# A change to a kernel

A Trainium2 kernel in Tile. Each change is traced through the code before it is run; then its result is given, and at the end why.

## The reference

~~~python
import numpy as np
import jax
import jax.numpy as jnp
def _softmax(x, axis=-1):
    return jax.nn.softmax(x, axis=axis)
def _gelu(x):
    return jax.nn.gelu(x, approximate=True)
def _silu(x):
    return jax.nn.silu(x)
def _sigmoid(x):
    return jax.nn.sigmoid(x)
def _layernorm(x, axis=-1, eps=1e-5):
    m = jnp.mean(x, axis=axis, keepdims=True)
    v = jnp.var(x, axis=axis, keepdims=True)
    return (x - m) / jnp.sqrt(v + eps)
def _scatter_add(tgt, idx, src, axis=0):
    return tgt.at[idx].add(src)
def _segment_sum(src, seg, n):
    return jax.ops.segment_sum(src, seg, n)
kernel_name = 'mk_adj_preln_d2_adj_512_031b8b'
def setup_inputs(seed: int = 0):
    np.random.seed(seed)
    _w = jnp.asarray
    def _rec_inputs():
        import jax
        import jax.numpy as jnp
        _gk = jax.random.key(seed)
        x = -8.776e-05 + 1 * jax.random.normal(jax.random.fold_in(_gk, 1), (3327, 512), jnp.float32)
        _w = (1.0 + jnp.arange(3327, dtype=jnp.float32)) ** -0.5
        _w = _w / _w.mean()
        _pij = jnp.clip(0.00240457 * _w[:, None] * _w[None, :], 0.0, 1.0)
        _a = jax.random.uniform(jax.random.fold_in(_gk, 2), (3327, 3327)) < _pij
        _a = jnp.logical_or(_a, jnp.eye(3327, dtype=bool))
        _af = _a.astype(jnp.float32)
        _af = _af * jax.random.uniform(jax.random.fold_in(_gk, 3), (3327, 3327), jnp.float32, 0.05, 1)
        adj = _af
        return x, adj
    x, adj = _rec_inputs()
    def _L0_gnn_setup():
        import jax, jax.numpy as jnp
        import numpy as np
        N, NFEAT, NHID = (10000, 512, 128)
        key = jax.random.key(seed)
        k_x, k_adj, k_w1, k_b1, k_w2, k_b2 = jax.random.split(key, 6)
        x = jax.random.normal(k_x, (N, NFEAT), dtype=jnp.float32)
        adj = jax.random.uniform(k_adj, (N, N), dtype=jnp.float32)
        s1 = 1.0 / np.sqrt(NHID)
        s2 = 1.0 / np.sqrt(NFEAT)
        W1 = jax.random.uniform(k_w1, (NFEAT, NHID), minval=-s1, maxval=s1, dtype=jnp.float32)
        b1 = jax.random.uniform(k_b1, (NHID,), minval=-s1, maxval=s1, dtype=jnp.float32)
        W2 = jax.random.uniform(k_w2, (NHID, NFEAT), minval=-s2, maxval=s2, dtype=jnp.float32)
        b2 = jax.random.uniform(k_b2, (NFEAT,), minval=-s2, maxval=s2, dtype=jnp.float32)
        return {'x': x, 'adj': adj, 'W1': W1, 'b1': b1, 'W2': W2, 'b2': b2}
    _L0_gnn_all = _L0_gnn_setup()
    _L0_gnn_in = {k: v for k, v in _L0_gnn_all.items() if k in ('W1', 'b1', 'W2', 'b2', )}
    del _L0_gnn_all
    def _L1_gnn_setup():
        import jax, jax.numpy as jnp
        import numpy as np
        N = 6144
        D_IN = 512
        D_OUT = 512
        DENSITY = 0.005
        key = jax.random.key(seed)
        ks = jax.random.split(key, 12)
        x = jax.random.normal(ks[0], (N, D_IN), dtype=jnp.float32)
        adj_a = (jax.random.uniform(ks[1], (N, N)) < DENSITY).astype(jnp.float32)
        adj_b = (jax.random.uniform(ks[2], (N, N)) < DENSITY).astype(jnp.float32)
        W_sa = jax.random.normal(ks[3], (D_IN, D_OUT), dtype=jnp.float32) * (1.414 / np.sqrt(D_IN + D_OUT))
        a_sa = jax.random.normal(ks[4], (1, 2 * D_OUT), dtype=jnp.float32) * (1.414 / np.sqrt(1 + 2 * D_OUT))
        stdv = 1.0 / np.sqrt(D_OUT)
        W_gcnb = jax.random.uniform(ks[5], (D_IN, D_OUT), minval=-stdv, maxval=stdv, dtype=jnp.float32)
        b_gcnb = jax.random.uniform(ks[6], (D_OUT,), minval=-stdv, maxval=stdv, dtype=jnp.float32)
        s = 1.0 / np.sqrt(2 * D_IN)
        Wa = jax.random.uniform(ks[7], (1, 2 * D_IN), minval=-s, maxval=s, dtype=jnp.float32)
        ba = jax.random.uniform(ks[8], (1,), minval=-s, maxval=s, dtype=jnp.float32)
        Wb = jax.random.uniform(ks[9], (1, 2 * D_IN), minval=-s, maxval=s, dtype=jnp.float32)
        bb = jax.random.uniform(ks[10], (1,), minval=-s, maxval=s, dtype=jnp.float32)
        return {'x': x, 'adj_a': adj_a, 'adj_b': adj_b, 'W_sa': W_sa, 'a_sa': a_sa, 'W_gcnb': W_gcnb, 'b_gcnb': b_gcnb, 'Wa': Wa, 'ba': ba, 'Wb': Wb, 'bb': bb}
    _L1_gnn_all = _L1_gnn_setup()
    _L1_gnn_in = {k: v for k, v in _L1_gnn_all.items() if k in ('W_sa', 'a_sa', 'W_gcnb', 'b_gcnb', 'Wa', 'ba', 'Wb', 'bb', )}
    del _L1_gnn_all
    return {
        "x": x,
        "adj": adj,
        "L0_gnn_W1": _L0_gnn_in["W1"],
        "L0_gnn_b1": _L0_gnn_in["b1"],
        "L0_gnn_W2": _L0_gnn_in["W2"],
        "L0_gnn_b2": _L0_gnn_in["b2"],
        "L1_gnn_W_sa": _L1_gnn_in["W_sa"],
        "L1_gnn_a_sa": _L1_gnn_in["a_sa"],
        "L1_gnn_W_gcnb": _L1_gnn_in["W_gcnb"],
        "L1_gnn_b_gcnb": _L1_gnn_in["b_gcnb"],
        "L1_gnn_Wa": _L1_gnn_in["Wa"],
        "L1_gnn_ba": _L1_gnn_in["ba"],
        "L1_gnn_Wb": _L1_gnn_in["Wb"],
        "L1_gnn_bb": _L1_gnn_in["bb"],
    }
def reference(x, adj, L0_gnn_W1, L0_gnn_b1, L0_gnn_W2, L0_gnn_b2, L1_gnn_W_sa, L1_gnn_a_sa, L1_gnn_W_gcnb, L1_gnn_b_gcnb, L1_gnn_Wa, L1_gnn_ba, L1_gnn_Wb, L1_gnn_bb):
    import jax
    import jax.numpy as jnp
    def _L0_gnn_ref(x, adj, W1, b1, W2, b2):
        import jax, jax.numpy as jnp
        import numpy as np
        N, NFEAT, NHID = (10000, 512, 128)
        h = jax.nn.relu(adj @ (x @ W1) + b1)
        out = adj @ (h @ W2) + b2
        return out
    def _L1_gnn_ref(x, adj_a, adj_b, W_sa, a_sa, W_gcnb, b_gcnb, Wa, ba, Wb, bb):
        import jax, jax.numpy as jnp
        import numpy as np
        N = 6144
        D_IN = 512
        D_OUT = 512
        DENSITY = 0.005
        type_sum_a = adj_a @ x
        type_sum_b = adj_b @ x
        attn_a = jax.nn.sigmoid(jnp.concatenate([type_sum_a, x], axis=1) @ Wa.T + ba)
        attn_b = jax.nn.sigmoid(jnp.concatenate([type_sum_b, x], axis=1) @ Wb.T + bb)
        h = x @ W_sa
        Hd = h.shape[1]
        s_left = h @ a_sa[0, :Hd]
        s_right = h @ a_sa[0, Hd:]
        scores = s_left[:, None] + s_right[None, :]
        e = jnp.where(adj_a != 0, jnp.exp(-jax.nn.leaky_relu(scores, 0.01)), 0.0)
        attn = e / (jnp.sum(e, axis=1, keepdims=True) + 1e-05)
        x_a = attn @ h
        x_b = adj_b @ (x @ W_gcnb) + b_gcnb
        return jax.nn.sigmoid(attn_a * x_a + attn_b * x_b)
    h = jnp.maximum(_layernorm(x, axis=-1), 0.0)
    x = x + _L0_gnn_ref(h, adj, L0_gnn_W1, L0_gnn_b1, L0_gnn_W2, L0_gnn_b2)
    h = jnp.maximum(_layernorm(x, axis=-1), 0.0)
    x = x + _L1_gnn_ref(h, adj, adj, L1_gnn_W_sa, L1_gnn_a_sa, L1_gnn_W_gcnb, L1_gnn_b_gcnb, L1_gnn_Wa, L1_gnn_ba, L1_gnn_Wb, L1_gnn_bb)
    return x
~~~

## The kernel

This version passes the check below. Parts that the changes do not touch are left out, as marked.

~~~python
from contextlib import ExitStack
from itertools import cycle, groupby
import concourse.bass as bass
import concourse.tile as tile
from concourse import mybir
from concourse.masks import make_identity
from concourse._compat import with_exitstack
F32 = mybir.dt.float32
AF = mybir.ActivationFunctionType
ALU = mybir.AluOpType
BF16 = mybir.dt.bfloat16
F16 = mybir.dt.float16
I32 = mybir.dt.int32
AX = mybir.AxisListType
P = 128
CW = 512
GW = 32
NQ = P // GW
HALF = P // 2
ROW = 520
LEAD = 3, 4
EH = 8
X_EARLY, X_LATE, X_LEAD = 5, 7, 4
SEG = 4
WAKE = 14
W_CHUNK, W_FROM = 5, 16
LISTED = 3
LISTS_FROM = 4
LN_EPS = 1e-5
MADE = "dldldld"
PLAN = """
# ... lines 32 to 36 left out
SPACE, QUIET = 1.4, 20.0
STEP = {"d": 0.93, "x": 0.93, "h": 0.93, "s": 1.1, "t": 0.6, "l": 0.5, "e": 0.0}
SUM_EPS = 1e-5
SLOPE = 0.01
LEAST_SCORE = -8872.0
LEAST_LOGIT = -88.0
TOP = 3, 4, 5, 9, 10, 11, 21, 24
OWN = TOP + (1, 6, 7, 8, 12, 13, 14, 15, 17, 18)
def list_rooms(n_blocks):
    rooms = [0, 8, 7, 5, 4, 4, 4, 4, 4] + n_blocks * [3]
    rooms[21] = rooms[24] = 2
    return rooms[:n_blocks]
# ... lines 49 to 66 left out
):
    nc = tc.nc
    NP, D = x.shape
    HID = W1.shape[1]
    NB = NP // P
    KD = D // P
    chunks = [(c0, min(CW, NP - c0)) for c0 in range(0, NP, CW)]
    back = [(c0, CW) for c0 in range(NP - CW, NP % CW - 1, -CW)]
    if NP % CW:
        back.append((0, NP % CW))
    back[-3:-1] = back[-2], back[-3]
    listed_chunks = back[:LISTED]
    ND = listed_chunks[-1][0]
    dense_chunks = [(c0, min(CW, ND - c0)) for c0 in range(0, ND, CW)]
# ... lines 81 to 84 left out
    NG = NP // GW
# ... lines 86 to 88 left out
    NL = 2 * sum(rooms)
    keep = ctx.enter_context(tc.tile_pool(name="keep", bufs=1))
    dram = ctx.enter_context(tc.tile_pool(name="dram", bufs=1, space=bass.MemoryType.DRAM))
    psA = ctx.enter_context(tc.tile_pool(name="psA", bufs=4, space=bass.MemoryType.PSUM))
    psB = ctx.enter_context(tc.tile_pool(name="psB", bufs=4, space=bass.MemoryType.PSUM))
    def bank(pool, name):
        return pool.tile([P, CW], F32, tag="bank", name=name)
    def kept(shape, name, dtype=F32):
        return keep.tile(shape, dtype, tag=name, name=name)
    ident = kept([P, P], "ident")
    make_identity(nc, ident)
    ones = kept([P, 1], "ones")
    nc.vector.memset(ones, 1.0)
# ... lines 102 to 106 left out
    for _ in range(WAKE):
        nc.tensor.matmul(awake[:, :P], ident, ident, start=True, stop=True)
    W_sa_sb = kept([P, KD, D], "W_sa_sb")
    node = [kept([P, 3], f"node{i}") for i in range(NB)]
    s_left = {}
    s_hub = kept([P, P], "s_hub")
    x1_dram = [dram.tile([P, D], F32, tag=f"x1_{i}", name=f"x1_{i}") for i in range(NB)]
    h_dram = dram.tile([NP, ROW], F32, tag="h_rows", name="h_rows")
    g_dram = dram.tile([NP, HID], F32, tag="g_rows", name="g_rows")
    w_dram = dram.tile([2, D], F32, tag="w_scores", name="w_scores")
# ... lines 117 to 119 left out
    ae = [
        kept([P, 2 * (r + extra[i]), 2 * GW], f"ae{i}") if r else None for i, r in enumerate(rooms)
    ]
    def segments(i):
        r = rooms[i] + extra[i]
        n = -(-r // SEG) - (r == SEG + 1)
        cuts = [-(-r * k // n) for k in range(n + 1)]
        return list(zip(cuts, cuts[1:]))
    hubp = ctx.enter_context(tc.tile_pool(name="hubp", bufs=6))
    a_hub = hubp.tile([P, NB, P], F32, tag="a_hub", name="a_hub", bufs=1)
    es_hub = hubp.tile([P, P], F32, tag="es", name="es_hub", bufs=1)
    NR = 12
    GR = 24
    AE_PER = 2
    rows = [
        hubp.tile([P, 2, ROW], F32, tag=f"rows{k}", name=f"rows{k}", bufs=1) for k in range(NR // 2)
    ]
    hrow = [t[:, k, :] for t in rows for k in range(2)]
    def made_row(i):
        return hrow[place[i] % NR]
    for t in rows:
        nc.vector.memset(t[:, :, D:], 0.0)
    def gather(dst, table, rows, last):
        return nc.gpsimd.indirect_dma_start(
            out=dst, out_offset=None, in_=table,
            in_offset=bass.IndirectOffsetOnAxis(ap=rows, axis=0),
            bounds_check=last, oob_is_err=False,
        )
    adj_groups = adjT.rearrange("j (b i) -> (j b) i", i=GW)
    listed, fetched = set(), [0] * NB
    def gather_adj():
        order = []
        for n, (c0, w) in enumerate(back):
            order += range(c0 // P, (c0 + w) // P)[:: 1 if n < LISTED else -1]
        for i in order:
# ... lines 155 to 157 left out
            for k0, k1 in segments(i):
                for q in range(2):
                    for k in range(max(k0, extra[i]), k1):
# ... lines 161 to 164 left out
                        yield gather(
                            ae[i][:, 2 * k0 + q * (k1 - k0) + k - k0, :GW], adj_groups,
                            row_a[:, f : f + 1], NP * NG - 1,
                        )
    def load_own(i, load):
        n = segments(i)[0][1]
        for k in range(extra[i]):
            for h in range(2):
                cols = slice(i * P + h * HALF, i * P + (h + 1) * HALF)
                rows = slice(0, HALF) if k else cols
                load(
                    ae[i][h * HALF : (h + 1) * HALF, k : k + n + 1 : n, :GW],
                    adjT[rows, cols].rearrange("j (q i) -> j q i", i=GW),
                )
    columns = gather_adj()
    def pace(g, matmul):
        tc.add_manual_dep(
            g.ins, matmul.ins.name,
            mybir.DependencyInfo(mybir.DependencyClass.Sync, mybir.DependencyReason.DATA),
            reason="pace",
        )
    def gather_behind(matmul):
        g = next(columns, None)
        if g is not None:
            pace(g, matmul)
    def queued(*insts):
        behind = ExitStack()
        for inst in insts:
            if inst is not None:
                behind.enter_context(tc.issue_after(inst.ins))
        return behind
    def ln_relu(dst, src, pool, name, stats_behind=(), root_behind=(), relu_behind=()):
        stats = pool.tile([P, 6], F32, tag="bn6", name=f"bn_{name}", bufs=3)
        with queued(*stats_behind):
            nc.vector.bn_stats(stats, src)
        ln = pool.tile([P, 5], F32, tag="ln5", name=f"ln_{name}", bufs=3)
# ... lines 201 to 210 left out
    def ln_relu_by_sum(dst, src, ln, meanwhile):
        mean = nc.vector.tensor_scalar(ln[:, 1:2], ln[:, 0:1], -1.0 / D, None, op0=ALU.mult)
        with queued(mean):
            meanwhile()
        nc.scalar.activation(dst, src, AF.Square, bias=ln[:, 1:2], accum_out=ln[:, 2:3])
        nc.scalar.activation(ln[:, 3:4], ln[:, 2:3], AF.Ln, bias=eps, scale=1.0 / D)
        nc.scalar.activation(ln[:, 4:5], ln[:, 3:4], AF.Exp, scale=-0.5)
        nc.vector.tensor_tensor(ln[:, 0:1], ln[:, 1:2], ln[:, 4:5], ALU.mult)
        return nc.scalar.activation(dst, src, AF.Relu, bias=ln[:, 0:1], scale=ln[:, 4:5])
    def masked_exp(e, adj):
        nc.vector.scalar_tensor_tensor(e, e, SLOPE, e, op0=ALU.mult, op1=ALU.max)
        done = nc.scalar.activation(e, e, AF.Exp, scale=-1.0)
        nc.vector.scalar_tensor_tensor(e, adj, 0.0, e, op0=ALU.not_equal, op1=ALU.mult)
        return done
    def scores(e, s_l, s_r):
        nc.vector.tensor_scalar(e, s_l, s_r, LEAST_SCORE, op0=ALU.add, op1=ALU.max)
    with (
        tc.tile_pool(name="l0", bufs=1) as l0,
        tc.tile_pool(name="l0w", bufs=2) as l0w,
        tc.tile_pool(name="adjp", bufs=6) as adjp,
        ExitStack() as scope,
    ):
        first_pass = scope.enter_context(ExitStack())
        l0p = first_pass.enter_context(tc.tile_pool(name="l0p", bufs=2))
        def load_adj(j, c, name, n=1):
            c0, w = c
            t = adjp.tile([P, 2 * CW], F32, tag="adj", name=f"{name}_{c0}_{j}")
            t = t[:, : n * w].rearrange("p (k i) -> p k i", i=w)
            rows = adjT[j * P : (j + n) * P, c0 : c0 + w]
            nc.sync.dma_start(t, rows.rearrange("(k p) i -> p k i", p=P))
            return t
        NU = D // HID
# ... lines 243 to 246 left out
        b1_col = l0.tile([HID, 1], F32, tag="b1_col", name="b1_col")
        b2_row = l0.tile([P, D], F32, tag="b2_row", name="b2_row")
        W2_sb = l0.tile([HID, D], F32, tag="W2_sb", name="W2_sb")
        w_rows = l0.tile([P, 2, D], F32, tag="w_rows", name="w_rows")
        nc.scalar.dma_start(b1_col, b1)
        HUB_LOADS = 5
        def load_hub(k, load):
            rows = slice(k * NB // HUB_LOADS * P, (k + 1) * NB // HUB_LOADS * P)
            load(
                a_hub[:, k * NB // HUB_LOADS : (k + 1) * NB // HUB_LOADS, :],
                adjT[rows, :P].rearrange("(j p) i -> p j i", p=P),
            )
        def load_weights(k, load):
            if k < KD:
                load(W_sa_sb[:, k, :], W_sa[k * P : (k + 1) * P, :])
            elif k == KD:
                load(W2_sb, W2)
        own_order = iter([
            i for c0, w in back for i in range(c0 // P, (c0 + w) // P) if i in OWN
        ])
        def load_behind(added, n, j):
            def load(out, in_):
                pace(nc.scalar.dma_start(out, in_), added)
            if j == 3 and n <= HUB_LOADS:
                load_hub(n - 1, load)
            if j == 13:
                load_weights(n - 1, load)
            if n > 1 and j in (3, 6, 10, 16, 19):
                for i in own_order:
                    load_own(i, load)
                    break
# ... lines 278 to 280 left out
        def load_x(i):
            xs[i] = l0w.tile([P, D], F32, tag="x", name=f"x_{i}", bufs=X_EARLY)
            x_loaded[i] = nc.sync.dma_start(xs[i], x[i * P : (i + 1) * P, :])
        def normalize(i):
            hs[i] = l0w.tile([P, D], F32, tag="h", name=f"h_{i}", bufs=GR // NU)
            with tc.high_priority():
                scaled[i], _ = ln_relu(
                    hs[i], xs.pop(i), l0w, f"a{i}", [scaled.get(i - 2)],
                    [h_turned.get(i - 3), u_made.get(i - 4)],
                    [h_turned.get(i - 2), u_made.get(i - 3)],
                )
        def turn_h(i):
            h = hs.pop(i)
            pt = bank(psB, f"pt_{i}")
            for k in range(KD):
                nc.tensor.transpose(pt[:, k * P : (k + 1) * P], h[:, k * P : (k + 1) * P], ident)
            hs[i] = hTs[i % 2]
            h_turned[i] = nc.scalar.copy(hs[i].rearrange("p k n -> p (k n)"), pt)
        def make_u(i):
            hT = hs.pop(i)
            pu = bank(psB, f"pu_{i}")
            for k in range(KD):
                nc.tensor.matmul(
                    pu[:, :HID], hT[:, k, :], W1_sb[:, k, :], start=(k == 0), stop=(k == KD - 1)
                )
            u_made[i] = nc.scalar.copy(u[i], pu[:, :HID])
        def make_g(c, acc):
            c0, w = c
            gT = l0w.tile([HID, CW], F32, tag="gT", name=f"gT_{c0}", bufs=3)
            relu = nc.scalar.activation(gT[:, :w], acc[:, :w], AF.Relu, bias=b1_col)
            return relu, lambda: turn_g(c, gT, relu)
        def turn_g(c, gT, relu):
            c0, w = c
            n = w // P
            pg = bank(psB, f"pg_{c0}")
            for b in range(w // P):
                nc.tensor.transpose(pg[:, b * P : (b + 1) * P], gT[:, b * P : (b + 1) * P], ident)
            gs = l0.tile([P, n, HID], F32, tag=f"g{c0}", name=f"g{c0}")
            nc.vector.tensor_copy(gs, pg[:, :w].rearrange("p (b f) -> p b f", f=HID))
            with tc.issue_after(relu.ins):
                nc.scalar.dma_start(g_dram[c0 : c0 + w, :].rearrange("(b p) f -> p b f", p=P), gs)
            for b in range(n):
                g[c0 // P + b] = gs[:, b, :]
        def kept0(shape, name, dtype):
            return l0p.tile(shape, dtype, tag=name, name=name, bufs=1)
        MG = CW // GW
        NT = NB + 1
        begin = kept0([P, MG, NB], "begin", BF16)
        apart = kept0([P, NQ], "apart", BF16)
        before = kept0([P, P], "before", BF16)
        shift = kept0([P, P], "shift", BF16)
        every = kept0([P, P], "every", BF16)
        steps = [kept0([P, MG, NT], f"step{k}", BF16) for k in range(2)]
        limit = kept0([P, NG], "limit", F16)
        size = kept0([P, NG], "size", BF16)
        lower = kept0([P, 1], "lower", F32)
        place_row = kept0([P, max(rooms) * HALF], "place_row", F16)
        place_col = kept0([P, NL], "place_col", F16)
        group_col = kept0([P, NL], "group_col", F16)
        def make_constants():
            nc.vector.memset(begin, 1.0)
            nc.vector.memset(begin[:, :, 0:1], 0.0)
            nc.vector.memset(apart, 1.0)
            for h in range(2):
                nc.vector.memset(apart[h * HALF : (h + 1) * HALF, 2 * h : 2 * h + 2], 0.0)
            for t in steps:
                nc.vector.memset(t[:, :, NB:NT], 1.0)
                nc.vector.memset(t[0:1, :, NB:NT], 0.0)
# ... lines 349 to 358 left out
            nc.gpsimd.affine_select(
                lower, lower, pattern=[[0, 1]], compare_op=ALU.is_ge, fill=0.0, base=-HALF,
                channel_multiplier=1,
            )
            first_iota = nc.gpsimd.iota(
                place_row, pattern=[[1, max(rooms) * HALF]], base=0, channel_multiplier=0,
                allow_small_or_imprecise_dtypes=True,
            )
            tc.add_manual_dep(
# ... lines 368 to 374 left out
            for r, run in groupby(rooms[1:]):
                n = len(list(run))
                cols = slice(first[i0], first[i0] + n * 2 * r)
                nc.gpsimd.memset(limit[:, NQ * i0 : NQ * (i0 + n)], float(r * HALF))
                nc.gpsimd.iota(
                    place_col[:, cols], pattern=[[0, 2 * n], [HALF, r]], base=0,
                    channel_multiplier=1, allow_small_or_imprecise_dtypes=True,
                )
# ... lines 383 to 387 left out
            yield
            for t, by in ((place_col, -float(HALF)), (group_col, 2.0)):
                nc.vector.scalar_tensor_tensor(
                    t, lower.to_broadcast([P, NL]), by, t, op0=ALU.mult, op1=ALU.add
                )
            yield
            for t in ae[1:]:
                nc.gpsimd.memset(t[:, :, :GW], 0.0)
            behind.close()
        def make_lists(nth, most):
            c0, w = back[nth]
            g0, n = c0 // GW, w // GW
            def small(shape, name, dtype, bufs=1):
                return l0p.tile(shape, dtype, tag=name, name=f"{name}_{c0}", bufs=bufs)
            with tc.high_priority():
                flag = small([P, MG, NB], "flag", BF16)
                nc.vector.tensor_scalar(flag[:, :n, :], most[:, :n, :], 0.0, None, op0=ALU.is_gt)
                for b in range(w // P):
                    if extra[c0 // P + b]:
# ... lines 407 to 409 left out
                        if extra[c0 // P + b] > 1:
                            nc.vector.memset(flag[:HALF, groups, 0:1], 0.0)
                upto = small([P, MG, NB], "upto", BF16)
                flat = "p b j -> p (b j)"
# ... lines 414 to 425 left out
            p_off = bank(psB, f"p_off_{c0}")
            nc.tensor.matmul(p_off[:, :n], before, count[:, :n], start=True, stop=True)
            nc.tensor.matmul(p_off[:, MG : MG + n], every, count[:, :n], start=True, stop=True)
            offset = small([P, MG], "offset", F32)
            with tc.high_priority():
# ... lines 431 to 435 left out
            p_sh = bank(psB, f"p_sh_{c0}")
            nc.tensor.matmul(
                p_sh[:, : n * NB], shift, after[:, :n, :].rearrange(flat), start=True, stop=True
            )
# ... lines 440 to 451 left out
            for batch in batches:
# ... lines 453 to 458 left out
                at = l0p.tile([P, CW // NT, 2, HALF], BF16, tag="at", name=f"at_{f0}")
                for i, q in batch:
                    r, k = rooms[i], col[i, q]
                    for h in range(2):
                        b = NQ * i + 2 * h + q - g0
                        nc.vector.tensor_scalar(
                            at[:, k : k + r, h, :],
                            place_row[:, : r * HALF].rearrange("p (k m) -> p k m", m=HALF),
                            offset[:, b : b + 1], None, op0=ALU.is_ge,
                        )
# ... lines 469 to 471 left out
                for i, q in batch:
                    for k in range(col[i, q], col[i, q] + rooms[i]):
                        for h in range(2):
                            nc.tensor.matmul(
                                plv[h * HALF : (h + 1) * HALF, k, :], at[:, k, h, :],
                                step[:, NQ * i + 2 * h + q - g0, :], start=True, stop=True,
                            )
                yield
                past = l0p.tile([P, CW // NT, NB], BF16, tag="past", name=f"past_{f0}", bufs=1)
# ... lines 481 to 484 left out
                jb = l0p.tile([P, CW // NT], F32, tag="jb", name=f"jb_{f0}")
# ... lines 486 to 507 left out
        def score_weights(j, behind):
            if not W_FROM <= j < W_FROM + 2 * KD:
                return
            s, k = divmod(j - W_FROM, KD)
            junk = l0w.tile([P, D], BF16, tag="junk", name=f"junk_w_{s}_{k}", bufs=1)
            with queued(behind):
                nc.vector.scalar_tensor_tensor(
                    junk, W_sa_sb[:, k, :], 1.0, a_rows[s], op0=ALU.mult, op1=ALU.mult,
                    accum_out=w_sums[s][:, k : k + 1],
                )
        def turn_score_weights(behind):
            for s in range(2):
                pw = bank(psB, f"pw_{s}")
                with queued(behind):
                    for k in range(KD):
                        nc.tensor.transpose(
                            pw[:, k * P : (k + 1) * P],
                            w_sums[s][:, k : k + 1].to_broadcast([P, P]), ident,
                        )
                nc.vector.tensor_copy(w_rows[:, s, :], pw)
            nc.scalar.dma_start(w_dram.unsqueeze(0), w_rows[0:1, :, :])
        lists, constants = iter(()), make_constants()
        for n, c in enumerate(back):
# ... lines 531 to 533 left out
            most = l0p.tile([P, MG, NB], F32, tag="most", name=f"most_{c0}")
            if n == W_CHUNK:
                w_sums = [l0w.tile([P, KD], F32, tag="w_col", name=f"w_col_{s}") for s in range(2)]
                a_rows = [
                    l0w.tile([P, D], F32, tag="h", name=f"a_row_{s}", bufs=GR // NU) for s in range(2)
# ... lines 539 to 541 left out
            for j in range(NB):
# ... lines 543 to 554 left out
                a = tile_a[:, j % per, :]
                added = nc.tensor.matmul(
                    acc[:, :w], u[j], a[:, :w], start=(j == 0), stop=(j == NB - 1)
                )
                if n and j == 1:
                    with queued(added):
                        rest_of_g()
                both = 2 if n else 1
                if j % both == 0:
                    tiles = tile_a[:, j % per : j % per + both, :]
                    with queued(scaled[min(j + 3, NB - 1)] if n == 0 else None):
                        reduced = nc.vector.tensor_reduce(
                            most[:, : w // GW, j : j + both],
                            tiles.rearrange("p k (b i) -> p b k i", i=GW),
                            axis=AX.X, op=ALU.max, apply_absolute_value=True,
                        )
                if n == W_CHUNK:
                    score_weights(j, reduced)
                if n > W_CHUNK and j == 4:
                    turn_score_weights(added)
                if j >= LISTS_FROM * CW // w:
                    next(lists, None)
                if j % 4 if w == CW else j % 2:
                    gather_behind(added)
                if n:
                    load_behind(added, n, j)
                if n == 0 and j % 2 == 0:
                    with queued(scaled[min(j + 3, NB - 1)]):
                        next(constants, None)
            for work in (lists, constants):
                for _ in work:
                    pass
            chunk_end, rest_of_g = make_g(c, acc)
            if n == len(back) - 1:
                rest_of_g()
            if n == 3:
                with tc.issue_after(chunk_end.ins):
                    nc.scalar.dma_start(b2_row, b2.partition_broadcast(P))
            lists = make_lists(n, most)
            next(lists)
        assert next(own_order, None) is None
        nc.vector.tensor_scalar(b2_row, b2_row, 0.5, None, op0=ALU.add)
        acc_hub = [bank(psA, f"acc_hub_{k}") for k in range(2)]
        with queued(chunk_end):
            nc.scalar.preload_act_table_set("natural_log_exp_and_others")
        def score(i, h, s, into):
            junk = l0w.tile([P, D], BF16, tag="junk", name=f"junk_{i}_{s}", bufs=1)
            return nc.vector.scalar_tensor_tensor(
                junk, h, 1.0, w_rows[:, s, :], op0=ALU.mult, op1=ALU.mult, accum_out=into
            )
        def store_row(i):
            nc.sync.dma_start(h_dram[i * P : (i + 1) * P, :], made_row(i))
        early = 0, *range(back[0][0] // P, NB)
        rows_made, unmade, unstored = set(), [], []
        last_row, on_pe = [None, None, None], [None]
        def behind_pe():
            return queued(on_pe[0])
        made, sTs = iter(made_order), {}
        x_order, b2_order = iter(made_order), iter(made_order)
        def load_next():
            for i in x_order:
                late = place[i] % (X_EARLY + X_LATE) >= X_EARLY
                pool, tag, bufs = (x_pool[0], "xb", X_LATE) if late else (l0w, "x", X_EARLY)
                xs[i] = pool.tile([P, D], F32, tag=tag, name=f"xb_{i}", bufs=bufs)
                nc.sync.dma_start(xs[i], x[i * P : (i + 1) * P, :])
                break
        def add_b2():
            for i in b2_order:
                nc.vector.tensor_tensor(xs[i], xs[i], b2_row, ALU.add)
                break
        x_pool = []
        def make_row():
            i = next(made)
            load_next()
            x1 = xs.pop(i)
            assert place[i] - NR < len(e_added)
            with tc.high_priority():
                px = bank(psB, f"px_{i}")
                with behind_pe():
                    on_pe[0] = last_row[2] = nc.tensor.matmul(
                        px, sTs.pop(i), W2_sb, start=True, stop=True
                    )
                ln = l0w.tile([P, 5], F32, tag="ln5", name=f"ln_b{i}", bufs=3)
# ... lines 638 to 650 left out
            unstored.append(i)
            while len(unstored) > (0 if place[i] > NB - 7 else 3):
                store_row(unstored.pop(0))
        def turn_scores(c):
            c0, w = c
            blocks = [i for i in range(c0 // P, (c0 + w) // P) if i in early]
            w = len(blocks) * P
            pl = bank(psB, f"pl_{c0}")
            with behind_pe():
                for b, i in enumerate(blocks):
                    on_pe[0] = nc.tensor.transpose(
                        pl[:, b * P : (b + 1) * P], node[i][:, 0:1].to_broadcast([P, P]), ident
                    )
            left = kept([P, w // P, 2 * GW], f"s_left{c0}")
            plv = pl[:, :w].rearrange("p (b i) -> p b i", i=P)
            nc.scalar.copy(left[:HALF], plv[:HALF, :, :HALF])
            nc.scalar.copy(left[HALF:], plv[HALF:, :, HALF:])
            if c0 == 0:
                nc.scalar.copy(s_hub, pl[:, :P])
# ... lines 670 to 672 left out
        def turned_sums(c, sT):
            c0, w = c
            for b in range(w // P):
                sTs[c0 // P + b] = sT[:, b * P : (b + 1) * P]
        added_hubs = [0, 0]
        def add_hub(k, i, s, n):
            added_hubs[k] += 1
            return nc.tensor.matmul(
                acc_hub[k], s, made_row(i)[:, :D], start=(n == 0), stop=(n == NB - 1)
            )
        def rest_of_hubs(k, until):
            last = None
            for n in range(added_hubs[k], until):
                i = made_order[n]
                while k and i not in e_hub:
                    make_e_hub()
                with queued(last):
                    last = add_hub(k, i, e_hub[i] if k else a_hub[:, i, :], n)
                if k:
                    e_added.add(i)
            return last
        def add_hubs():
            def add(k, i, s, n):
                with behind_pe():
                    on_pe[0] = add_hub(k, i, s, n)
            for n, i in enumerate(made_order):
                while i not in rows_made:
                    yield
                add(0, i, a_hub[:, i, :], n)
                if i not in e_hub:
                    make_e_hub()
                yield
                if n:
                    before_i = made_order[n - 1]
                    add(1, before_i, e_hub[before_i], n - 1)
                    e_added.add(before_i)
                    yield
            add(1, made_order[-1], e_hub[made_order[-1]], NB - 1)
        e_hub, e_added, last_e = {}, set(), [None, None]
        def make_e_hub():
            n = len(e_hub)
            if n == NB:
                return
            i = made_order[n]
            if i not in rows_made or n - len(e_added) >= EH:
                return
            e = e_hub[i] = hubp.tile([P, P], F32, tag="e_hub", name=f"e_hub_{i}", bufs=EH)
# ... lines 720 to 725 left out
        def slots():
            for c0, w in listed_chunks:
                for i in range(c0 // P, (c0 + w) // P):
                    for k in range(rooms[i]):
                        for q in range(2):
                            yield first[i] + q * rooms[i] + k
        g_slots, g_rows, g_tile, g_last = list(slots()), {}, [None], [None]
        g_count, owed = {"taken": 0, "summed": 0}, [0.0]
        def gather_g():
            n = g_count["taken"]
            g_count["taken"] += 1
            f = g_slots[n]
            if n % NU == 0:
                g_tile[0] = l0w.tile([P, D], F32, tag="h", name=f"g_row_{f}", bufs=GR // NU)
            g_rows[f] = g_tile[0][:, n % NU * HID : (n % NU + 1) * HID]
            return gather(g_rows[f], g_dram[:, :], row_h[:, f : f + 1], NP - 1)
        def gather_one():
            with queued(g_last[0]):
                n = g_count["taken"]
                if n < len(g_slots) and n // NU * NU < g_count["summed"] // NU * NU + GR:
                    made = gather_g()
                else:
                    made = next(columns, None)
            if made is not None:
                pace(made, on_pe[0])
                g_last[0] = made
        def list_sums():
            for c0, w in listed_chunks:
                acc = bank(psB, f"acc_s_{c0}")
                for b, i in enumerate(range(c0 // P, (c0 + w) // P)):
                    r = rooms[i] + extra[i]
                    assert fetched[i] == 2 * rooms[i]
                    with behind_pe():
                        for k0, k1 in segments(i):
                            for kk in range(k0, k1):
                                for q in range(2):
                                    if kk < extra[i]:
                                        t = g_top if kk else g[i]
                                    else:
                                        t = g_rows.pop(first[i] + q * rooms[i] + kk - extra[i])
                                    for h in range(2):
                                        half_p = slice(h * HALF, (h + 1) * HALF)
                                        part = slice((2 * h + q) * GW, (2 * h + q + 1) * GW)
                                        on_pe[0] = nc.tensor.matmul(
                                            acc[part, b * P : (b + 1) * P],
                                            ae[i][half_p, 2 * k0 + q * (k1 - k0) + kk - k0, :GW],
                                            t[half_p, :], start=(kk == 0), stop=(kk == r - 1),
                                        )
                    g_count["summed"] += 2 * rooms[i]
                    if i * P < c0 + w - P:
                        yield
                s = l0w.tile([P, CW], F32, tag="gT", name=f"s_{c0}", bufs=3)
                with tc.high_priority():
                    nc.scalar.copy(s[:, :w], acc[:, :w])
                yield
                pt = bank(psB, f"pt_s_{c0}")
                with behind_pe():
                    for b in range(w // P):
                        on_pe[0] = nc.tensor.transpose(
                            pt[:, b * P : (b + 1) * P], s[:, b * P : (b + 1) * P], ident
                        )
                sT = l0w.tile([HID, CW], F32, tag="gT", name=f"sT_{c0}", bufs=3)
                with tc.high_priority():
                    nc.scalar.copy(sT[:, :w], pt[:, :w])
                turned_sums((c0, w), sT)
                yield
        hubs = add_hubs()
        g_top = ae[1][:, : HID // GW, GW:]
        for h in range(2):
            nc.scalar.dma_start(
                g_top[h * HALF : (h + 1) * HALF],
                g_dram[:HALF, :].rearrange("j (k f) -> j k f", f=GW),
            )
        order = [i for c0, w in back for i in range(c0 // P, (c0 + w) // P)]
        def dense_sums():
            for c, (c0, w) in enumerate(dense_chunks):
                acc = bank(psA, f"acc_g_{c0}")
                per = 2 * CW // w
                for n, j in enumerate(order):
                    if n % per == 0:
                        a = load_adj(j, (c0, w), "a2", min(per, NB - n))
                    with behind_pe():
                        on_pe[0] = nc.tensor.matmul(
                            acc[:, :w], g[j], a[:, n % per, :], start=(n == 0), stop=(n == NB - 1)
                        )
                    if c == 0 and n >= LISTS_FROM:
                        next(lists, None)
                    if c == 0 and n < 4:
                        gather_behind(on_pe[0])
                    if n == NB - 1:
                        sT = l0w.tile([HID, CW], F32, tag="gT", name=f"sT_{c0}", bufs=3)
                        with tc.high_priority():
                            nc.scalar.copy(sT[:, :w], acc[:, :w])
                        turned_sums((c0, w), sT)
                    yield
                if c == 0:
                    for _ in lists:
                        pass
                    nc.vector.tensor_reduce(overflow, size, axis=AX.X, op=ALU.max)
                    first_pass.close()
                    x_pool.append(scope.enter_context(tc.tile_pool(name="l0x", bufs=1)))
                    for _ in range(X_LEAD):
                        load_next()
        dense, summing, ends = dense_sums(), list_sums(), iter((dense_chunks[0], listed_chunks[0]))
        does = {
            "d": lambda: next(dense, None), "s": lambda: next(summing), "t": lambda: next(summing),
            "x": make_row, "l": lambda: turn_scores(next(ends)), "h": lambda: next(hubs),
            "e": make_e_hub,
        }
        for _ in range(X_EARLY):
# ... lines 836 to 841 left out
        for what in plan:
            does[what]()
            owed[0] += STEP[what]
            left -= STEP[what]
            if owed[0] >= SPACE and left > QUIET:
                owed[0] -= SPACE
                gather_one()
        next(dense, None)
        assert not unstored and next(made, None) is None and next(ends, None) is None
    late_w = ctx.enter_context(tc.tile_pool(name="late_w", bufs=1))
    W_g_sb = late_w.tile([P, KD, D + 2], F32, tag="W_g_sb", name="W_g_sb")
    bg_row = late_w.tile([P, D], F32, tag="bg_row", name="bg_row")
    WH = (D + 2) // 2
# ... lines 855 to 857 left out
    bab_row = late_w.tile([P, 2], F32, tag="bab_row", name="bab_row")
    w_own = late_w.tile([P, 2, D], F32, tag="w_own", name="w_own")
    nc.sync.dma_start(w_own, w_self.partition_broadcast(P))
    nc.sync.dma_start(bab_row, b_ab.partition_broadcast(P))
    def own_logits(i, h, junk):
        for s in range(2):
            nc.vector.scalar_tensor_tensor(
                junk, h[:, :D], 1.0, w_own[:, s, :], op0=ALU.mult, op1=ALU.mult,
                accum_out=node[i][:, 1 + s : 2 + s],
            )
        nc.vector.tensor_tensor(node[i][:, 1:3], node[i][:, 1:3], bab_row, ALU.add)
# ... lines 869 to 877 left out
    def finish(pool, i, p_a, p_b, esum, cuts=(0, D)):
        x1 = pool.tile([P, D], F32, tag="x1", name=f"x1b_{i}")
        nc.sync.dma_start(x1, x1_dram[i])
        f = pool.tile([P, 3], F32, tag="f", name=f"f_{i}")
# ... lines 882 to 886 left out
        r = pool.tile([P, 3], F32, tag="r", name=f"r_{i}")
        nc.vector.reciprocal(r, f)
        nc.vector.tensor_tensor(f[:, 0:1], r[:, 0:1], r[:, 1:2], ALU.mult)
        vb = pool.tile([P, D], F32, tag="vb", name=f"vb_{i}")
        nc.vector.tensor_tensor(vb[:, WH:], p_b[1][:, : D - WH], bg_row[:, WH:], ALU.add)
        read_b = nc.vector.tensor_tensor(vb[:, :WH], p_b[0][:, :WH], bg_row[:, :WH], ALU.add)
        va = pool.tile([P, D], F32, tag="va", name=f"va_{i}")
# ... lines 894 to 901 left out
    with tc.tile_pool(name="spw", bufs=2) as spw:
        gathered, combined = [None], []
        own = [
            spw.tile([P, 2, ROW], F32, tag=f"hr{k}", name=f"hr{k}", bufs=1) for k in range(10)
# ... lines 906 to 908 left out
        def fetch_ae(n):
            for _ in range(n):
                with queued(gathered[0]):
                    gathered[0] = next(columns, None) or gathered[0]
        h_own = {}
        def load_row(i):
            h_own[i] = h = spw.tile([P, ROW], F32, tag="h_own", name=f"h_own_{i}", bufs=3)
            nc.sync.dma_start(h, h_dram[i * P : (i + 1) * P, :])
        def own_scores(i):
            if i not in s_left:
                nc.vector.scalar_tensor_tensor(
                    junk, h_own[i][:, :D], 1.0, w_left, op0=ALU.mult, op1=ALU.mult,
                    accum_out=node[i][:, 0:1],
                )
            own_logits(i, h_own[i], junk)
        def turn_score(i):
            if i in s_left:
                return None
            pl = bank(psB, f"pl_{i}")
            turned = nc.tensor.transpose(pl[:, :P], node[i][:, 0:1].to_broadcast([P, P]), ident)
            s_left[i] = spw.tile([P, 2 * GW], F32, tag="s_left", name=f"s_left_{i}", bufs=3)
            for h in range(2):
                half_p = slice(h * HALF, (h + 1) * HALF)
                nc.scalar.copy(s_left[i][half_p], pl[half_p, h * HALF : (h + 1) * HALF])
            return turned
        def attend(i, seg):
            r = rooms[i]
# ... lines 936 to 939 left out
            if k0 == 0:
                taken[i] = {"es": spw.tile([P, 2, GW], F32, tag="es", name=f"es_{i}")}
            es = taken[i]["es"]
            s_l = s_left[i].rearrange("p (q i) -> p q i", q=2)
            both = ae[i][:, 2 * k0 : 2 * k1, :]
            e = both[:, :, GW:]
            hr = taken[i][k0] = []
            for k in range(n):
# ... lines 948 to 954 left out
                for q in lists:
# ... lines 956 to 960 left out
                    lead = LEAD[i < NB - 8]
                    if k0 + k + q == extra[i] and len(combined) >= lead:
                        pace(gathered[0], combined[-lead])
                nc.vector.tensor_tensor(
                    e.rearrange("p (q k) i -> p k q i", q=2)[:, k],
                    s_l, hr[k][:, :, D : D + 1].to_broadcast([P, 2, GW]), ALU.add,
                )
            nc.vector.tensor_scalar(e, e, LEAST_SCORE, None, op0=ALU.max)
            exp = masked_exp(e, both[:, :, :GW])
            part = es
            if k0:
                part = spw.tile([P, 2, GW], F32, tag="part", name=f"part_{i}_{k0}")
# ... lines 973 to 978 left out
        def sums(i, seg):
# ... lines 980 to 984 left out
            for k in range(n):
                for q in range(2):
                    for h in range(2):
                        half_p = slice(h * HALF, (h + 1) * HALF)
                        added = nc.tensor.matmul(
                            taken[i]["acc"][h][q * HALF : (q + 1) * HALF, :],
                            both[half_p, q * n + k, :], taken[i][k0][k][half_p, q, :D],
                            start=(k0 + k == 0), stop=(k1 == rooms[i] + extra[i] and k == n - 1),
                        )
            return added
        def turn(i, ty, both_engines, tyT=None, halves=range(2)):
            tyT = tyT or spw.tile([P, KD, 2, P], F32, tag="tyT", name=f"tyT_{i}")
            for h in halves:
                pt = bank(psA, f"ptt_{i}_{h}")
                for k in range(KD):
                    moved = nc.tensor.transpose(
                        pt[:, k * P : (k + 1) * P], ty[h][:, k * P : (k + 1) * P], ident
                    )
                if i:
                    dst = tyT[:, :, :, h * HALF : (h + 1) * HALF].rearrange(
                        "p k s (g i) -> p k s g i", i=GW
                    )
                    src = pt.rearrange("p (k g s i) -> p k s g i", k=KD, g=2, s=2)
                else:
                    dst, src = tyT[:, :, h, :], pt.rearrange("p (k n) -> p k n", k=KD)
                if h and both_engines:
                    for s in range(2):
                        nc.scalar.copy(dst[:, :, s], src[:, :, s])
# ... lines 1013 to 1015 left out
        def add_up(i, es, p_s):
            if i:
                for h in range(2):
                    half_p = slice(h * HALF, (h + 1) * HALF)
                    last = nc.tensor.matmul(
                        p_s[half_p, :], es[half_p].rearrange("p q i -> p (q i)"), ones[half_p],
                        start=True, stop=True,
                    )
            else:
                last = nc.tensor.matmul(p_s, es, ones, start=True, stop=True)
            return last
        def weigh(i, tyT, es, cuts=(0, D), sums_first=False, between=None):
# ... lines 1028 to 1031 left out
            for n in (1, 0):
                for k in range(KD):
                    last = nc.tensor.matmul(
                        p_b[n][:, :WH], tyT[:, k, 0, :], W_g_sb[:, k, n * WH : (n + 1) * WH],
                        start=(k == 0), stop=(k == KD - 1),
                    )
            p_a = [bank(psA if n else psB, f"p_a_{i}_{n}") for n in range(len(cuts) - 1)]
            with queued(between(last) if between else None):
                for p, c0, c1 in zip(p_a, cuts, cuts[1:]):
                    for k in range(KD):
                        last = nc.tensor.matmul(
                            p[:, : c1 - c0], tyT[:, k, 1, :], W_sa_sb[:, k, c0:c1],
                            start=(k == 0), stop=(k == KD - 1),
# ... lines 1045 to 1050 left out
        def copy_out(i, acc, both_engines=False):
            ty = [spw.tile([P, D], F32, tag=f"ty{h}", name=f"ty_{i}_{h}") for h in range(2)]
            copied = nc.scalar.copy(ty[0], acc[0])
            if both_engines:
                nc.vector.tensor_copy(ty[1], acc[1])
            else:
                copied = nc.scalar.copy(ty[1], acc[1])
            return ty, copied
        ty = [spw.tile([P, D], F32, tag=f"ty{h}", name=f"ty_0_{h}") for h in range(2)]
# ... lines 1060 to 1166 left out
    with tc.If(over > 0):
        with (
            tc.tile_pool(name="again", bufs=1) as again,
            tc.tile_pool(name="again_w", bufs=2) as again_w,
        ):
            W2_sb = again.tile([HID, D], F32, tag="W2_again", name="W2_again")
            nc.sync.dma_start(W2_sb, W2)
            b2_row = again.tile([P, D], F32, tag="b2_again", name="b2_again")
            nc.sync.dma_start(b2_row, b2.partition_broadcast(P))
            nc.vector.tensor_scalar(b2_row, b2_row, 0.5, None, op0=ALU.add)
            w_rows = again.tile([P, 2, D], F32, tag="w_again", name="w_again")
            for s in range(2):
                nc.sync.dma_start(w_rows[:, s, :], w_dram[s, :].partition_broadcast(P))
            gs = again.tile([P, NB, HID], F32, tag="g_again", name="g_again")
            nc.sync.dma_start(gs, g_dram.rearrange("(j p) f -> p j f", p=P))
            def load_some(j, c0, w, name):
                t = again_w.tile([P, CW], F32, tag="adj", name=f"{name}_{c0}_{j}")
                nc.sync.dma_start(t[:, :w], adjT[j * P : (j + 1) * P, c0 : c0 + w])
                return t
            for c0, w in listed_chunks:
# ... lines 1187 to 1192 left out
                sT = again_w.tile([HID, CW], F32, tag="sT", name=f"sT_again_{c0}", bufs=1)
                nc.scalar.copy(sT[:, :w], acc[:, :w])
                for b in range(w // P):
                    i = c0 // P + b
                    x1 = again_w.tile([P, D], F32, tag="x1", name=f"x1_again_{i}")
# ... lines 1198 to 1205 left out
                    h = again_w.tile([P, ROW], F32, tag="h", name=f"h_again_{i}")
                    nc.vector.memset(h[:, D:], 0.0)
                    ln_relu(h[:, :D], x1, again_w, f"again{i}")
                    for s, into in ((1, h[:, D : D + 1]), (0, node[i][:, 0:1])):
                        junk = again_w.tile([P, D], BF16, tag="junk", name=f"junk_again_{i}_{s}", bufs=1)
# ... lines 1211 to 1215 left out
                    own_logits(
                        i, h, again_w.tile([P, D], BF16, tag="junk", name=f"junk_again_{i}", bufs=1)
                    )
        with (
            tc.tile_pool(name="l1", bufs=1) as l1,
            tc.tile_pool(name="l1w", bufs=2) as l1w,
        ):
            xh = [t[:, : D + 1] for t in hrow]
            for i in range(NR, NB):
                xh.append(l1.tile([P, D + 1], F32, tag=f"xh{i}", name=f"xh{i}"))
            for i in range(NB):
                nc.sync.dma_start(xh[i], h_dram[i * P : (i + 1) * P, : D + 1])
            def load_all(j, c, name):
                c0, w = chunks[c]
                t = l1w.tile([P, CW], F32, tag="adj", name=f"{name}_{c}_{j}")
                nc.sync.dma_start(t[:, :w], adjT[j * P : (j + 1) * P, c0 : c0 + w])
                return t
            def to_sbuf(c, acc, tag):
                w = chunks[c][1]
                t = l1.tile([P, KD, CW], F32, tag=tag, name=f"{tag}_{c}")
                for k in range(KD):
                    if k % 2:
                        nc.vector.tensor_copy(t[:, k, :w], acc[k][:, :w])
                    else:
                        nc.scalar.copy(t[:, k, :w], acc[k][:, :w])
                return t
            for c in range(len(chunks)):
# ... lines 1243 to 1250 left out
                s_all = l1w.tile([P, CW], F32, tag="s_all", name=f"s_all_{c}")
# ... lines 1252 to 1262 left out
                esum = l1w.tile([P, CW], F32, tag="esum", name=f"esumd_{c}", bufs=1)
                nc.vector.memset(esum, 0.0)
                for j in range(NB):
                    a = load_all(j, c, "a4")
                    e = l1w.tile([P, CW], F32, tag="e", name=f"e_{c}_{j}", bufs=1)
# ... lines 1268 to 1295 left out
def kernel(**inputs):
# ... lines 1297 to 1327 left out
    args = [
        nc.dram_tensor(k, v.shape, _mybir.dt.from_np(v.dtype), kind="ExternalInput").ap()
        for k, v in arrays.items()
    ]
    args.append(nc.dram_tensor("out_0_dram", (n_pad, d), F32, kind="ExternalOutput").ap())
# ... lines 1333 to 1337 left out
~~~

## The check

Each version is built for the chip and then run in the instruction-level simulator with its race detector on. The run must end, and the outputs must be finite and agree with the reference within bounds. A version can fail by a data race, a semaphore race, a deadlock, NaN or inf, wrong values, a read of memory that it has not written, or a refusal by the build. The simulator fills memory that was never written with NaN and refuses most reads of bytes that still belong to an earlier tile. Tile gives a tile its slot at its first write; tiles of one tag take their slots in the order in which the code first writes them, while other ready work may be reordered; a deadlock over slots is found when the kernel is built.

## Change 1, to the kernel above

~~~diff
--- before.py
+++ after.py
@@ -314,13 +314,14 @@
             n = w // P
             pg = bank(psB, f"pg_{c0}")
             for b in range(w // P):
-                nc.tensor.transpose(pg[:, b * P : (b + 1) * P], gT[:, b * P : (b + 1) * P], ident)
+                turned = nc.tensor.transpose(pg[:, b * P : (b + 1) * P], gT[:, b * P : (b + 1) * P], ident)
             gs = l0.tile([P, n, HID], F32, tag=f"g{c0}", name=f"g{c0}")
             nc.vector.tensor_copy(gs, pg[:, :w].rearrange("p (b f) -> p b f", f=HID))
             with tc.issue_after(relu.ins):
                 nc.scalar.dma_start(g_dram[c0 : c0 + w, :].rearrange("(b p) f -> p b f", p=P), gs)
             for b in range(n):
                 g[c0 // P + b] = gs[:, b, :]
+            return turned
         def kept0(shape, name, dtype):
             return l0p.tile(shape, dtype, tag=name, name=name, bufs=1)
         MG = CW // GW
@@ -585,8 +586,6 @@
                 for _ in work:
                     pass
             chunk_end, rest_of_g = make_g(c, acc)
-            if n == len(back) - 1:
-                rest_of_g()
             if n == 3:
                 with tc.issue_after(chunk_end.ins):
                     nc.scalar.dma_start(b2_row, b2.partition_broadcast(P))
@@ -791,11 +790,12 @@
                 yield
         hubs = add_hubs()
         g_top = ae[1][:, : HID // GW, GW:]
-        for h in range(2):
-            nc.scalar.dma_start(
-                g_top[h * HALF : (h + 1) * HALF],
-                g_dram[:HALF, :].rearrange("j (k f) -> j k f", f=GW),
-            )
+        def load_g_top():
+            for h in range(2):
+                nc.scalar.dma_start(
+                    g_top[h * HALF : (h + 1) * HALF],
+                    g_dram[:HALF, :].rearrange("j (k f) -> j k f", f=GW),
+                )
         order = [i for c0, w in back for i in range(c0 // P, (c0 + w) // P)]
         def dense_sums():
             for c, (c0, w) in enumerate(dense_chunks):
@@ -808,6 +808,10 @@
                         on_pe[0] = nc.tensor.matmul(
                             acc[:, :w], g[j], a[:, n % per, :], start=(n == 0), stop=(n == NB - 1)
                         )
+                    if c == 0 and n == 1:
+                        with behind_pe():
+                            on_pe[0] = rest_of_g()
+                        load_g_top()
                     if c == 0 and n >= LISTS_FROM:
                         next(lists, None)
                     if c == 0 and n < 4:
~~~

### Trace

1. The diff, hunk by hunk.
   - `turn_g`: the transpose result is named `turned` and returned. It touches a `pg_` bank of psB, the tile `g{c0}` in pool l0, and `g_dram` rows.
   - End of the `back` loop: the immediate `rest_of_g()` for the last chunk is removed.
   - g_top: the two scalar-queue loads move into `load_g_top()`. They write `ae[1][:, :4, GW:]` and read `g_dram[:64]`.
   - `dense_sums`: at c == 0, n == 1, `on_pe[0] = rest_of_g()` runs inside `behind_pe()`, followed by `load_g_top()`.

2. Which chunk is delayed? N = 3327 pads to NP = 3328, so NB = 26 and NP % CW = 256. `back` begins as 2816, 2304, 1792, 1280, 768, 256, each 512 wide, then (0, 256). The swap `back[-3:-1] = back[-2], back[-3]` gives 2816, 2304, 1792, 1280, 256, 768, (0, 256). The delayed call is therefore chunk (0, 256). It makes `g[0]`, `g[1]`, tile `g0` and `g_dram` rows 0 to 255. For n = 0..5 the call still happens in the following chunk, by `if n and j == 1`.

3. Does the name resolve? `rest_of_g` is assigned in the enclosing body and only read in `dense_sums`, so it is a closure variable. It holds the value from the last trip, and nothing reassigns it. Inside it, `lambda: turn_g(c, gT, relu)` binds `make_g`'s own c, gT and relu. The dense loop's c therefore does not leak in. `turned` exists because `w // P` = 2. All the other calls ignore the return value.

4. Does the dense pass read `g[0]` or `g[1]` too early? `order` runs 22..25, 18..21, 14..17, 10..13, 2..5, 6..9, 0, 1. Trip n = 0 reads g[22], n = 1 reads g[23], n = 12 reads g[10], n = 24 reads g[0], n = 25 reads g[1]. The call is made after the matmul of n = 1, so g[0] is filled 23 trips ahead. g[22] and g[23] were filled during chunk 1 of the first pass. Later dense chunks run after this one.

5. Do the list sums read something missing? `list_sums` takes `g[i]` only for some i in 22..25, 18..21, 14..17, all made before. It takes `g_top` where kk is 1 and extra exceeds 1. It also pops `g_rows`, which only `gather_g` fills. For block 22, rooms = 3, so six gathered slots must be traced first.

6. Can a `gather_g` be traced before `g_dram[0:256]` is written? That would be the dangerous case: the source is the whole `g_dram[:, :]`, and an earlier-traced read would have no dependency on a later-traced store. The printed caller is `gather_one`, and it needs `owed[0] >= SPACE`, 1.4. One "d" adds 0.93. The second "d" adds another, making 1.86, but `does[what]()` runs before the test. The second `next(dense)` is the n = 1 trip, so the store and the g_top loads are already traced.

7. Could the plan begin otherwise? PLAN and lines 836 to 841 are left out. The printed callees limit it. "x" pops `sTs[i]`, which needs a finished dense or list chunk. "s" pops gathered rows. "l" turns `node[i]` scores of rows not yet made. "h" only yields until a row is made, and "e" returns on an unmade row and costs 0. `pace(made, on_pe[0])` needs a PE instruction, so a gather before the first "d" fails in the old code as well. Only a useless "h" beside the first "d" would bring a gather forward. No printed line suggests one, and this remains the one unseen point. MADE's "dldldld" has three l's while `ends` holds two chunks, so it is not this plan and does not show "l" second.

8. The direct gathers in `dense_sums`: `gather_behind(on_pe[0])` for n < 4 draws from `columns`, which reads adjacency and not g_dram. At n = 1 it now waits for the second transpose instead of the matmul. That transpose needs only gT, ident and a psB bank, none of which comes from this gather.

9. Lifetime of gT for the last chunk. Tag "gT" has bufs=3. Its read now comes later, after two dense matmuls. The next tiles of that tag are `s_2816`, `sT_2816` and the dense `sT_`. A list copy needs four blocks of list sums, and the dense one comes at n = 25, so all are traced after the transposes. No fourth tile is awaited before this one's reader.

10. PSUM. `pg_0` needs one of psB's four banks. It is now requested after `lists = make_lists(n, most)` and `next(lists)`, where formerly it came before. Could a list bank be held across it? For chunks 0 to 5 the same sequence occurs: `next(lists)` at the chunk's end, then `rest_of_g()` at j == 1, while lists resume later. Here lists resume at n >= 4. The body of make_lists before its first yield is partly left out, but that part runs for each chunk, so its bank demand is no larger here. The two turned score banks are read by copies traced in chunk 6. The open accumulation `acc_g_` sits in a psA bank, and `pg_0` in another bank. The Trainium skill's PSUM page limits a clearing matmul to the bank it writes, so the transposes do not disturb acc_g's partial sums.

11. A cycle between queues? PE order: matmul n=0, matmul n=1, two transposes, later matmuls. The transposes wait for `relu` of chunk (0, 256), which waits for the first pass's last matmul, already ahead on PE. VectorE then copies pg to `gs`. The scalar queue issues the store after that copy, and the g_top loads after the store. The first two dense matmuls need sync-queue `a2` loads and old g tiles, neither of which depends on those scalar DMAs. `issue_after(relu.ins)` points backward. `behind_pe()` evaluates `on_pe[0]` before it is replaced, so it points at matmul n = 1 and not at itself.

12. Is the store to load order still guarded? The store and both g_top loads share the scalar queue, and the DMA page of the Trainium skill says that a shared queue does not order a later DMA's read behind an earlier write. The write of `g_dram[0:256]` and the read of `g_dram[:64]` are traced in that order on one DRAM tile, so a completion semaphore is placed between them. The gathers likewise follow the store in trace order.

13. Bytes of g_top. `ae[1]` has 2·(8 + extra) slots, so `:4` is in range, and 4·32 = 128 = HID. The constants clear `:GW` only, gathers and `load_own` write `:GW`, and `attend` writes the `GW:` half much later. Delaying the load meets no earlier reader. Engines, shapes and space are unchanged: tile `g0` has the same tag, size and pool, and is requested before `first_pass.close()` as before.

14. Remaining uses. No other printed line between the old and new places reads g[0], g[1], g_dram or g_top. Two `acc_hub` banks and the scalar table preload are independent. The fallback reads g_dram far later.

15. Weighing: the riskiest new access is the first `gather_g` on g_dram. The SPACE test, run only after `does[what]()`, closes it, since n = 1 is traced first. What stays open is the unseen plan text. The forecast is that the version will pass.

Verdict before the run: it passes the check (chance of passing: 90 in 100).

### Result

The version passed the check. It also gave the right result on a Trainium2 chip.

## Why change 1 passed

A near version produced NaN or inf:

~~~text
NonfiniteError: g_rows_147 has 8192 nan elements, 100%
~~~

From that version to this one:

~~~diff
--- before.py
+++ after.py
@@ -791,9 +791,10 @@
         hubs = add_hubs()
         g_top = ae[1][:, : HID // GW, GW:]
-        for h in range(2):
-            nc.scalar.dma_start(
-                g_top[h * HALF : (h + 1) * HALF],
-                g_dram[:HALF, :].rearrange("j (k f) -> j k f", f=GW),
-            )
+        def load_g_top():
+            for h in range(2):
+                nc.scalar.dma_start(
+                    g_top[h * HALF : (h + 1) * HALF],
+                    g_dram[:HALF, :].rearrange("j (k f) -> j k f", f=GW),
+                )
         order = [i for c0, w in back for i in range(c0 // P, (c0 + w) // P)]
         def dense_sums():
@@ -811,4 +812,5 @@
                         with behind_pe():
                             on_pe[0] = rest_of_g()
+                        load_g_top()
                     if c == 0 and n >= LISTS_FROM:
                         next(lists, None)
~~~

The easiest place to break was the source of `g_top`. Its two loads read `g_dram[:HALF, :]`. Those rows are written only by the `turn_g` store of chunk (0, 256), which is the one call that this change postpones into the dense pass. Tile builds dependencies from accesses in the order in which the code makes them. A load issued where it used to stand would meet no earlier writer and would wait for nothing.

The near version did that: it postponed `rest_of_g()` but left the two `nc.scalar.dma_start` loads after `hubs = add_hubs()`. Its message fits. `g_rows` is the name given to `g_dram`, and 8192 is 64 × 128, the size of `g_dram[:HALF, :]` with HID = 128. At 100% NaN, none of it had been written.

In the passing version, `load_g_top()` follows `on_pe[0] = rest_of_g()` in the same trip, c == 0 and n == 1. The store is thus recorded first and the loads wait for it. The DMA page says that sharing a queue would not order such a read behind the write, so the recorded dependency is what holds. `g[0]` is not needed until n = 24, and `list_sums` reads `g_top` later. The rule comes from the code, the message and how Tile tracks accesses.

The trace in hindsight. The forecast was right. Step 12 decided it: the store and the `g_dram[:64]` loads "are traced in that order on one DRAM tile". Step 15 ranked the first `gather_g` as riskiest, while the near version failed on the g_top loads. Step 12 had closed those, so the cause was still reached. Recounted: chunk order in step 2, n = 24 for g[0] in step 4, and 4·32 = 128 in step 13 all hold. Step 7 rested on the left-out PLAN and the lines before the plan loop, and step 10 on the partly left-out `make_lists`. The result settles both doubts for this build: no gather met unwritten rows, and the later `pg_0` bank caused no deadlock.

To carry over. When a change postpones the write of a DRAM tile, list every reader of those rows, and check that each is issued in the code after the write's new place, since Tile gives a read issued earlier nothing to wait for.
